# A change to a kernel

A Trainium2 kernel in raw Bass for eight cores. Each change is traced through the code before it is run; then its result is given, and at the end why.

## The inputs

From the reference program:

~~~python
kernel_name = 'mk_dlrm_tower_d1_rec_r8_fe93c4'
~~~

The reference program's inputs, by name, type and shape, before any split over the cores:

~~~text
dense_ctx: float32 [2048, 16]
ids: int32 [2048, 27]
tbl_0: float32 [1000, 128]
tbl_1: float32 [1250, 128]
tbl_2: float32 [1000, 128]
tbl_3: float32 [1000, 128]
tbl_4: float32 [12500, 128]
tbl_5: float32 [1250, 128]
tbl_6: float32 [1000, 128]
tbl_7: float32 [1000, 128]
tbl_8: float32 [12500, 128]
tbl_9: float32 [125000, 128]
tbl_10: float32 [12500, 128]
tbl_11: float32 [1000, 128]
tbl_12: float32 [1000, 128]
tbl_13: float32 [12500, 128]
tbl_14: float32 [12500, 128]
tbl_15: float32 [12500, 128]
tbl_16: float32 [1250, 128]
tbl_17: float32 [12500, 128]
tbl_18: float32 [1000, 128]
tbl_19: float32 [12500, 128]
tbl_20: float32 [1000, 128]
tbl_21: float32 [1000, 128]
tbl_22: float32 [1000, 128]
tbl_23: float32 [1000, 128]
tbl_24: float32 [12500, 128]
tbl_25: float32 [1000, 128]
tbl_26: float32 [1000, 128]
W_top1: float32 [367, 512]
b_top1: float32 [512]
W_top2: float32 [512, 256]
b_top2: float32 [256]
W_top3: float32 [256, 1]
~~~

## The kernel

This version passes the check below.

~~~python
from contextlib import ExitStack
import numpy as np
import concourse.bass as bass
from concourse import mybir
F32 = mybir.dt.float32
F32R = mybir.dt.float32r
I32 = mybir.dt.int32
ALU = mybir.AluOpType
ACT = mybir.ActivationFunctionType
P = 128
CORES = 8
BATCH = 2048
B = BATCH // CORES
HALVES = B // P
F = 27
D = 128
CTX = 16
H1, H2 = 512, 256
PAIRS = F * (F - 1) // 2
ROWS = 1000
CHUNKS = -(-ROWS // P)
ONE_HOT = (0, 2, 3, 6, 11, 12, 20, 21, 22, 23, 25, 26)
UNIT = 2
HOT_UNITS = len(ONE_HOT) // UNIT
RAW_SLOTS = 4
SPLIT_SLOTS = 4
HOT_SLOTS = 3
ACT_CHUNKS = (0, 2, 2, 1, 2, 2)
GATHERED = tuple(f for f in range(F) if f not in ONE_HOT)
SIZES = (4, 4, 4, 3)
assert sum(SIZES) == len(GATHERED)
ROW_ORDER = [(h, k) for h in range(HALVES) for k in range(len(SIZES))]
ROW_UNITS = [GATHERED[sum(SIZES[:k]):sum(SIZES[:k + 1])] for k in range(len(SIZES))]
COLUMNS = ONE_HOT + GATHERED
PACE = ((0, 0, 0, 0), (0, 0, 0, 0), (0, 1, 1, 1), (2, 2, 2),
        (3, 4, 4, 4), (5, 6, 6, 6), (7, 8, 8, 8), (9, 10, 10))
FS = 32
J = 4
DUPS = FS - F
COPIES = ((0, 32, 10, 0, 4), (1, 32, 14, 0, 4), (2, 32, 18, 0, 4), (3, F, 22, 0, 4))
OVER = ((2, 21, 5, 3, 1), (3, 21, 6, 0, 4), (0, 10, 21, 0, 4), (1, DUPS, 1, 0, 4), (2, 10, 25, 0, 2))
CTX_Q = 3
CTX_ROWS = slice(32 * CTX_Q + F, 32 * CTX_Q + FS)
CTX_J = J
CTX_PAD = DUPS * CTX_J - CTX
STRIP = P // 4
GROUPS = 8
BANKS = 8
X_BANKS = (0, 1)
GRAM_BANKS = (range(4, 8), range(0, 4))
L1_BANKS = (4, 5, 4, 5)
L2_BANKS = ((6, 7), (0, 1))
Y_BANK = 2
assert GROUPS * len(GRAM_BANKS[0]) == STRIP
ACT_SAMPLES = (0, 1)
DVE_SAMPLES = (2, 3)
T1 = H1 // P
T2 = H2 // P
W3_AT = T1 * H2
B1_AT = W3_AT + T2
B2_AT = B1_AT + T1
REST = B2_AT + T2
WHOLE_UNITS = 1
WHOLE = WHOLE_UNITS * UNIT
assert WHOLE <= RAW_SLOTS
FILLS = (("hot", 0), ("hot", 1), ("row", 0, 0), ("hot", 2), ("row", 0, 1), ("row", 0, 2), ("hot", 3),
         ("row", 0, 3), ("hot", 4), ("row", 1, 0), ("hot", 5), ("row", 1, 1), ("row", 1, 2), ("row", 1, 3))
def fills_of(h):
    return 1 + max(i for i, s in enumerate(FILLS) if s[0] == "hot" or s[1] <= h)
def build(nc, ids, hot_ids, ctx_t, tables, hot_tables, w1z, rest, out):
    ctx = ExitStack()
    with ctx:
        def sb(name, shape, dt=F32):
            return ctx.enter_context(nc.sbuf_tensor(name, shape, dt))
        def psum(name, shape):
            return ctx.enter_context(nc.psum_tensor(name, shape, F32))
        def sem(name):
            return ctx.enter_context(nc.semaphore(name))
        ident = sb("ident", [P, P])
        row_of = sb("row_of", [P, CHUNKS])
        minus_row = sb("minus_row", [P, CHUNKS])
        ids_sb = sb("ids_sb", [P, HALVES, F], I32)
        hot_ids_sb = sb("hot_ids_sb", [P, HOT_UNITS, UNIT * B], I32)
        raw = sb("raw", [P, RAW_SLOTS, CHUNKS * D])
        tab_hi = sb("tab_hi", [P, SPLIT_SLOTS, CHUNKS * D], F32R)
        tab_lo = sb("tab_lo", [P, SPLIT_SLOTS, CHUNKS * D], F32R)
        one_hot = sb("one_hot", [P, HOT_SLOTS, CHUNKS, UNIT * B], F32R)
        rows = sb("rows", [P, HALVES, len(GATHERED), D])
        x = sb("x", [P, B, FS])
        z = sb("z", [P, J, B])
        w1 = sb("w1", [P, J, H1])
        rest_sb = sb("rest_sb", [P, REST])
        h1 = sb("h1", [P, T1, B])
        h2 = sb("h2", [P, T2, B])
        y = sb("y", [1, B])
        banks = psum("banks", [P, BANKS, 512])
        y_ps = banks[0:1, Y_BANK, 0:B]
        def w2(k, c):
            return rest_sb[:, k * H2 + c * P:k * H2 + (c + 1) * P]
        def w3(c):
            return rest_sb[:, W3_AT + c:W3_AT + c + 1]
        def b1(t):
            return rest_sb[:, B1_AT + t:B1_AT + t + 1]
        def b2(c):
            return rest_sb[:, B2_AT + c:B2_AT + c + 1]
        ids_loaded = sem("ids_loaded")
        hot_ids_loaded = [sem(f"hot_ids_loaded{u}") for u in range(HOT_UNITS)]
        raw_loaded = [sem(f"raw_loaded{i}") for i in range(RAW_SLOTS)]
        w1_loaded = sem("w1_loaded")
        rest_loaded = sem("rest_loaded")
        ctx_loaded = sem("ctx_loaded")
        gathered = [[sem(f"gathered{h}_{k}") for k in range(len(SIZES))] for h in range(HALVES)]
        stored = sem("stored")
        ident_zero = sem("ident_zero")
        ident_done = sem("ident_done")
        row_done = sem("row_done")
        x_dups_done = sem("x_dups_done")
        oh_ready = sem("oh_ready")
        oh_act_ready = sem("oh_act_ready")
        distance_done = sem("distance_done")
        minus_row_done = sem("minus_row_done")
        hot_done = sem("hot_done")
        tab_hi_done = sem("tab_hi_done")
        tab_lo_done = sem("tab_lo_done")
        transposed = sem("transposed")
        x_out = sem("x_out")
        gram_ready = sem("gram_ready")
        z_under_act = sem("z_under_act")
        z_under_dve = sem("z_under_dve")
        z_act = sem("z_act")
        z_dve = sem("z_dve")
        l1_ready = sem("l1_ready")
        relu1_act = sem("relu1_act")
        relu1_dve = sem("relu1_dve")
        l2_ready = sem("l2_ready")
        relu2_act = sem("relu2_act")
        relu2_dve = sem("relu2_dve")
        y_ready = sem("y_ready")
        y_done = sem("y_done")
        def half(h):
            return slice(h * P, (h + 1) * P)
        def copy_pairs(engine, copy, h, samples, under, signal):
            src = banks[:, GRAM_BANKS[h][0]:GRAM_BANKS[h][-1] + 1, 0:GROUPS * 2 * F].rearrange(
                "p a (g e m) -> p e m a g", e=2, m=F)
            dst = z[:, :, half(h)].rearrange("p j (s a g) -> p s j a g", s=4, g=GROUPS)
            def place(s, rect):
                q, rows, column, j, n = rect
                return copy(dst[32 * q:32 * q + rows, s, j:j + n],
                            src[32 * s:32 * s + rows, s % 2, column:column + n])
            engine.wait_ge(gram_ready, h + 1)
            for s in samples:
                for rect in COPIES:
                    last = place(s, rect)
                last.then_inc(under, 1)
            for n, s in enumerate(samples):
                engine.wait_ge(under, len(samples) * h + n + 1)
                for rect in OVER:
                    last = place(s, rect)
            last.then_inc(signal, 1)
        block = ctx.enter_context(nc.Block())
        @block.sync
        def _(sp):
            def load_hot_ids(u):
                sp.dma_start(hot_ids_sb[:, u, :],
                             hot_ids[u:u + 1, :].to_broadcast([P, UNIT * B])).then_inc(hot_ids_loaded[u], 16)
            def load_table(i):
                before = i - RAW_SLOTS
                if 0 <= before < WHOLE:
                    sp.wait_ge(hot_done, before + 1)
                elif before >= 0:
                    sp.wait_ge(tab_lo_done, before - WHOLE + 1)
                sp.dma_start(raw[:, i % RAW_SLOTS, :], hot_tables[i, :, :]).then_inc(raw_loaded[i % RAW_SLOTS], 16)
            sp.dma_start(ids_sb[:, :, :], ids.rearrange("(h p) f -> p h f", p=P)).then_inc(ids_loaded, 16)
            load_hot_ids(0)
            for i in range(RAW_SLOTS):
                load_table(i)
                load_hot_ids(i + 1)
            load_hot_ids(5)
            sp.dma_start(z[CTX_ROWS, 0:CTX_J, :], ctx_t.rearrange("(r j) b -> r j b", j=CTX_J)).then_inc(ctx_loaded, 16)
            for i in range(RAW_SLOTS, len(ONE_HOT)):
                load_table(i)
            sp.dma_start(w1[:, :, :], w1z).then_inc(w1_loaded, 16)
            sp.dma_start(rest_sb[:, :], rest).then_inc(rest_loaded, 16)
            sp.wait_ge(y_done, 1)
            sp.dma_start(out.rearrange("b o -> o b"), y[:, :]).then_inc(stored, 16)
            sp.wait_ge(stored, 16)
        @block.gpsimd
        def _(pool):
            pool.memset(ident[:, :], 0.0).then_inc(ident_zero, 1)
            pool.wait_ge(ident_zero, 1)
            pool.affine_select(out=ident[:, :], in_=ident[:, :], compare_op=ALU.not_equal, fill=1.0,
                               base=0, pattern=[[-1, P]], channel_multiplier=1).then_inc(ident_done, 1)
            pool.iota(row_of[:, :], pattern=[[1, CHUNKS]], base=0, channel_multiplier=CHUNKS,
                      allow_small_or_imprecise_dtypes=True).then_inc(row_done, 1)
            pool.wait_ge(ids_loaded, 16)
            for portion, (h, k) in enumerate(ROW_ORDER):
                for f, tables_first in zip(ROW_UNITS[k], PACE[portion]):
                    if tables_first:
                        pool.wait_ge(hot_done, tables_first)
                    pool.indirect_dma_start(
                        out=rows[:, h, GATHERED.index(f), :], out_offset=None, in_=tables[f][:, :],
                        in_offset=bass.IndirectOffsetOnAxis(ap=ids_sb[:, h, f:f + 1], axis=0),
                    ).then_inc(gathered[h][k], 16)
        @block.vector
        def _(dve):
            def compare(u, chunks):
                dve.wait_ge(hot_ids_loaded[u], 16)
                if u >= HOT_SLOTS:
                    dve.wait_ge(hot_done, UNIT * (u - HOT_SLOTS + 1))
                for c in chunks:
                    dve.tensor_scalar(one_hot[:, u % HOT_SLOTS, c, :], hot_ids_sb[:, u, :],
                                      row_of[:, c:c + 1], None, ALU.is_equal).then_inc(oh_ready, 1)
            def split_table(i):
                dve.wait_ge(tab_hi_done, i - WHOLE + 1)
                slot = (i - WHOLE) % SPLIT_SLOTS
                dve.tensor_tensor(tab_lo[:, slot, :], raw[:, i % RAW_SLOTS, :], tab_hi[:, slot, :].bitcast(F32),
                                  ALU.subtract).then_inc(tab_lo_done, 1)
            def copy_dups():
                dve.wait_ge(x_out, FILLS.index(("hot", (DUPS - 1) // UNIT)) + 1)
                dve.tensor_copy(x[:, :, F:FS], x[:, :, 0:DUPS]).then_inc(x_dups_done, 1)
            def copy_z(h):
                copy_pairs(dve, dve.tensor_copy, h, DVE_SAMPLES, z_under_dve, z_dve)
            def relu1(h, t):
                if (h, t) == (0, 1):
                    dve.wait_ge(rest_loaded, 16)
                dve.wait_ge(l1_ready, T1 * h + t + 1)
                dve.tensor_scalar(h1[:, t, half(h)], banks[:, L1_BANKS[t], 0:P], b1(t), 0.0,
                                  ALU.add, ALU.max).then_inc(relu1_dve, 1)
            def relu2(h):
                dve.wait_ge(l2_ready, h + 1)
                dve.tensor_scalar(h2[:, 1, half(h)], banks[:, L2_BANKS[h][1], 0:P], b2(1), 0.0,
                                  ALU.add, ALU.max).then_inc(relu2_dve, 1)
            dve.wait_ge(row_done, 1)
            compare(0, range(8))
            compare(1, range(6))
            compare(2, range(6))
            split_table(2)
            split_table(3)
            compare(3, range(5))
            split_table(4)
            compare(3, range(5, 7))
            split_table(5)
            split_table(6)
            split_table(7)
            compare(4, range(6))
            split_table(8)
            split_table(9)
            compare(5, range(6))
            split_table(10)
            split_table(11)
            copy_dups()
            copy_z(0)
            copy_z(1)
            relu1(0, 1)
            relu1(0, 3)
            relu2(0)
            relu1(1, 1)
            relu1(1, 3)
            relu2(1)
            dve.wait_ge(y_ready, HALVES)
            dve.tensor_copy(y[:, :].rearrange("o (h i s) -> o h s i", h=HALVES, s=4),
                            y_ps.rearrange("o (h s i) -> o h s i", h=HALVES, s=4)).then_inc(y_done, 1)
        @block.scalar
        def _(act):
            act.wait_ge(row_done, 1)
            act.activation(minus_row[:, :], row_of[:, :], ACT.Copy, scale=-1.0).then_inc(minus_row_done, 1)
            def compare(u):
                act.wait_ge(minus_row_done, 1)
                act.wait_ge(hot_ids_loaded[u], 16)
                if u >= HOT_SLOTS:
                    act.wait_ge(hot_done, UNIT * (u - HOT_SLOTS + 1))
                chunks = range(CHUNKS - ACT_CHUNKS[u], CHUNKS)
                for c in chunks:
                    act.activation(one_hot[:, u % HOT_SLOTS, c, :], hot_ids_sb[:, u, :], ACT.Abs,
                                   bias=minus_row[:, c:c + 1]).then_inc(distance_done, 1)
                for n, c in enumerate(chunks):
                    act.wait_ge(distance_done, sum(ACT_CHUNKS[:u]) + n + 1)
                    at = one_hot[:, u % HOT_SLOTS, c, :]
                    act.activation(at, at.bitcast(F32), ACT.Relu, bias=1.0, scale=-1.0).then_inc(oh_act_ready, 1)
            def split_table(i):
                act.wait_ge(raw_loaded[i % RAW_SLOTS], 16 * (i // RAW_SLOTS + 1))
                if i - WHOLE >= SPLIT_SLOTS:
                    act.wait_ge(hot_done, i - SPLIT_SLOTS + 1)
                act.copy(tab_hi[:, (i - WHOLE) % SPLIT_SLOTS, :], raw[:, i % RAW_SLOTS, :]).then_inc(tab_hi_done, 1)
            def copy_x(unit, s0, ns, at):
                c = COLUMNS.index(unit[0])
                act.copy(x[:, s0:s0 + ns, c:c + len(unit)],
                         banks[:, X_BANKS[at % len(X_BANKS)], 0:len(unit) * ns].rearrange("p (f b) -> p b f", b=ns)
                         ).then_inc(x_out, 1)
            def copy_hot(u):
                act.wait_ge(hot_done, UNIT * (u + 1))
                copy_x(ONE_HOT[UNIT * u:UNIT * u + UNIT], 0, B, FILLS.index(("hot", u)))
            def copy_rows(h, k):
                act.wait_ge(transposed, ROW_ORDER.index((h, k)) + 1)
                copy_x(ROW_UNITS[k], h * P, P, FILLS.index(("row", h, k)))
            def copy_z(h):
                copy_pairs(act, act.copy, h, ACT_SAMPLES, z_under_act, z_act)
            def relu1(h, t):
                if (h, t) == (0, 0):
                    act.wait_ge(rest_loaded, 16)
                act.wait_ge(l1_ready, T1 * h + t + 1)
                act.activation(h1[:, t, half(h)], banks[:, L1_BANKS[t], 0:P], ACT.Relu,
                               bias=b1(t)).then_inc(relu1_act, 1)
            def relu2(h):
                act.wait_ge(l2_ready, h + 1)
                act.activation(h2[:, 0, half(h)], banks[:, L2_BANKS[h][0], 0:P], ACT.Relu,
                               bias=b2(0)).then_inc(relu2_act, 1)
            compare(1)
            compare(2)
            split_table(2)
            split_table(3)
            copy_hot(0)
            compare(3)
            split_table(4)
            split_table(5)
            copy_hot(1)
            split_table(6)
            copy_rows(0, 0)
            split_table(7)
            copy_hot(2)
            copy_rows(0, 1)
            split_table(8)
            copy_rows(0, 2)
            split_table(9)
            compare(4)
            copy_hot(3)
            copy_rows(0, 3)
            split_table(10)
            split_table(11)
            compare(5)
            copy_hot(4)
            copy_rows(1, 0)
            copy_hot(5)
            copy_rows(1, 1)
            copy_rows(1, 2)
            copy_rows(1, 3)
            copy_z(0)
            copy_z(1)
            relu1(0, 0)
            relu1(0, 2)
            relu2(0)
            relu1(1, 0)
            relu1(1, 2)
            relu2(1)
        @block.tensor
        def _(pe):
            def bank_free(fill):
                at = FILLS.index(fill)
                if at >= len(X_BANKS):
                    pe.wait_ge(x_out, at - len(X_BANKS) + 1)
                return banks[:, X_BANKS[at % len(X_BANKS)], :]
            def hot_unit(u):
                dst = bank_free(("hot", u))
                whole = u < WHOLE_UNITS
                for i in range(UNIT):
                    table = UNIT * u + i
                    slot = (table - WHOLE) % SPLIT_SLOTS
                    if whole:
                        pe.wait_ge(raw_loaded[table], 16)
                        parts = [raw[:, table, :]]
                    else:
                        pe.wait_ge(tab_lo_done, table - WHOLE + 1)
                        parts = [tab_hi[:, slot, :], tab_lo[:, slot, :]]
                    for c in range(CHUNKS):
                        if i == 0:
                            own = CHUNKS - ACT_CHUNKS[u]
                            if c < own:
                                pe.wait_ge(oh_ready, CHUNKS * u - sum(ACT_CHUNKS[:u]) + c + 1)
                            else:
                                pe.wait_ge(oh_act_ready, sum(ACT_CHUNKS[:u]) + c - own + 1)
                        hot = one_hot[:, u % HOT_SLOTS, c, i * B:(i + 1) * B]
                        if whole:
                            hot = hot.bitcast(F32)
                        for n, part in enumerate(parts):
                            last = pe.matmul(dst[:, i * B:(i + 1) * B], part[:, c * D:(c + 1) * D], hot,
                                             start=(c == n == 0), stop=(c == CHUNKS - 1 and n == len(parts) - 1))
                    last.then_inc(hot_done, 1)
            def row_unit(h, k):
                dst = bank_free(("row", h, k))
                if (h, k) == (0, 0):
                    pe.wait_ge(ident_done, 1)
                pe.wait_ge(gathered[h][k], 16 * len(ROW_UNITS[k]))
                for i, f in enumerate(ROW_UNITS[k]):
                    last = pe.transpose(dst[:, i * P:(i + 1) * P], rows[:, h, GATHERED.index(f), :], ident[:, :])
                last.then_inc(transposed, 1)
            def gram(h):
                pe.wait_ge(x_out, fills_of(h))
                if h == 0:
                    pe.wait_ge(x_dups_done, 1)
                for i in range(STRIP):
                    bank, at = GRAM_BANKS[h][i // GROUPS], i % GROUPS * 2 * F
                    for s in (0, 2):
                        s0 = h * P + 4 * i + s
                        last = pe.matmul(banks[32 * s:32 * s + 2 * FS, bank, at:at + 2 * F],
                                         x[:, s0:s0 + 2, :].rearrange("p b f -> p (b f)"), x[:, s0:s0 + 2, 0:F],
                                         start=True, stop=True)
                last.then_inc(gram_ready, 1)
            def wait_relu1(h, t):
                pe.wait_ge(relu1_dve if t % 2 else relu1_act, T1 // 2 * h + t // 2 + 1)
            def layer1(h, t):
                if (h, t) == (0, 0):
                    pe.wait_ge(w1_loaded, 16)
                    pe.wait_ge(ctx_loaded, 16)
                if t == 0:
                    pe.wait_ge(z_act, h + 1)
                    pe.wait_ge(z_dve, h + 1)
                if L1_BANKS[t] in L1_BANKS[:t]:
                    wait_relu1(h, t - 2)
                dst = banks[:, L1_BANKS[t], 0:P]
                for j in range(J):
                    last = pe.matmul(dst, w1[:, j, t * P:(t + 1) * P], z[:, j, half(h)],
                                     start=(j == 0), stop=(j == J - 1))
                last.then_inc(l1_ready, 1)
            def layer2(h, t):
                if (h, t) == (0, 0):
                    pe.wait_ge(rest_loaded, 16)
                wait_relu1(h, t)
                for c in range(T2):
                    last = pe.matmul(banks[:, L2_BANKS[h][c], 0:P], w2(t, c), h1[:, t, half(h)],
                                     start=(t == 0), stop=(t == T1 - 1))
                if t == T1 - 1:
                    last.then_inc(l2_ready, 1)
            def layer3(h):
                for c, done in enumerate((relu2_act, relu2_dve)):
                    pe.wait_ge(done, h + 1)
                    last = pe.matmul(y_ps[:, half(h)], w3(c), h2[:, c, half(h)], start=(c == 0), stop=(c == T2 - 1))
                last.then_inc(y_ready, 1)
            hot_unit(0)
            hot_unit(1)
            row_unit(0, 0)
            hot_unit(2)
            row_unit(0, 1)
            row_unit(0, 2)
            hot_unit(3)
            row_unit(0, 3)
            hot_unit(4)
            row_unit(1, 0)
            hot_unit(5)
            row_unit(1, 1)
            row_unit(1, 2)
            row_unit(1, 3)
            gram(0)
            gram(1)
            layer1(0, 0)
            layer1(0, 1)
            layer2(0, 0)
            layer1(0, 2)
            layer2(0, 1)
            layer1(0, 3)
            layer2(0, 2)
            layer2(0, 3)
            layer1(1, 0)
            layer1(1, 1)
            layer3(0)
            layer2(1, 0)
            layer1(1, 2)
            layer2(1, 1)
            layer1(1, 3)
            layer2(1, 2)
            layer2(1, 3)
            layer3(1)
def w1_rows():
    column = np.full((4, FS, J), -1)
    for q, rows, first, j, n in COPIES + OVER:
        column[q, :rows, j:j + n] = range(first, first + n)
    unused = PAIRS + CTX
    at = np.full((4, FS, J), unused)
    met = set()
    for cell in np.ndindex(*column.shape):
        a, b = sorted((COLUMNS[cell[1] % F], COLUMNS[column[cell]]))
        if column[cell] >= 0 and a != b and (a, b) not in met:
            met.add((a, b))
            at[cell] = a * F - a * (a + 1) // 2 + b - a - 1
    at[CTX_Q, F:FS, 0:CTX_J] = (PAIRS + np.arange(CTX + CTX_PAD).clip(max=CTX)).reshape(-1, CTX_J)
    assert sorted(at[at != unused]) == [*range(unused)]
    return at.reshape(P, J)
def by_strip(a):
    return a.reshape(len(a), -1, STRIP, 4).swapaxes(2, 3).reshape(len(a), -1)
def by_partition(a):
    return a.reshape(-1, P, a.shape[-1]).transpose(1, 0, 2).reshape(P, -1)
def kernel(**inputs):
    import concourse.bacc as bacc
    from concourse.bass_utils import run_bass_kernel_spmd as run
    nc = bacc.Bacc("TRN2", target_bir_lowering=False, num_devices=CORES)
    arrays = [{} for _ in range(CORES)]
    def given(name, of_core):
        for core in range(CORES):
            arrays[core]["in_" + name] = of_core[core]
        a = of_core[0]
        return nc.dram_tensor("in_" + name, a.shape, mybir.dt.from_np(a.dtype), kind="ExternalInput").ap()
    def repeated(name, a):
        return given(name, [np.ascontiguousarray(a)] * CORES)
    def split(name, a, axis, shape):
        return given(name, [np.ascontiguousarray(part).reshape(shape) for part in np.split(a, CORES, axis)])
    ids = np.asarray(inputs["ids"])
    w1 = np.asarray(inputs["W_top1"])
    padded = np.concatenate([w1, np.zeros((1, H1), w1.dtype)])
    rest = np.concatenate([by_partition(np.asarray(a).reshape(-1, n)) for a, n in (
        (inputs["W_top2"], H2), (inputs["W_top3"], 1), (inputs["b_top1"], 1), (inputs["b_top2"], 1))], 1)
    hot = [np.asarray(inputs[f"tbl_{f}"]) for f in ONE_HOT]
    pad = np.zeros((P * CHUNKS - ROWS, D), hot[0].dtype)
    hot_tables = np.stack([np.concatenate([t, pad]).reshape(P, CHUNKS * D) for t in hot])
    args = [split("ids", ids, 0, (B, F)),
            split("hot_ids", ids.T[list(ONE_HOT)], 1, (HOT_UNITS, UNIT * B)),
            split("ctx_t", by_strip(np.pad(np.asarray(inputs["dense_ctx"]).T, ((0, CTX_PAD), (0, 0)))), 1,
                  (CTX + CTX_PAD, B)),
            {f: repeated(f"tbl_{f}", inputs[f"tbl_{f}"]) for f in GATHERED},
            repeated("hot_tables", hot_tables), repeated("w1z", padded[w1_rows()]), repeated("rest", rest)]
    out = nc.dram_tensor("out_0", (B, 1), F32, kind="ExternalOutput").ap()
    build(nc, *args, out)
    r = run(nc, arrays, core_ids=list(range(CORES)))
    return np.concatenate([r.results[core]["out_0"] for core in range(CORES)])
~~~

## The check

Each version is built for the chip and then run in the instruction-level simulator with its race detector on. The run must end, and the outputs must be finite and agree with the reference within bounds. A version can fail by a data race, a semaphore race, a deadlock, NaN or inf, wrong values, a read of memory that it has not written, or a refusal by the build. The simulator fills memory that was never written with NaN and refuses most reads of bytes that still belong to an earlier tile.

## Change 1, to the kernel above

~~~diff
--- before.py
+++ after.py
@@ -48,9 +48,9 @@
 BANKS = 8
 X_BANKS = (0, 1)
 GRAM_BANKS = (range(4, 8), range(0, 4))
-L1_BANKS = (4, 5, 4, 5)
-L2_BANKS = ((6, 7), (0, 1))
-Y_BANK = 2
+L1_BANKS = GRAM_BANKS
+L2_BANKS = ((4, 5), (6, 7))
+Y_BANK = 0
 assert GROUPS * len(GRAM_BANKS[0]) == STRIP
 ACT_SAMPLES = (0, 1)
 DVE_SAMPLES = (2, 3)
@@ -181,7 +181,7 @@
                 load_table(i)
             sp.dma_start(w1[:, :, :], w1z).then_inc(w1_loaded, 16)
             sp.dma_start(rest_sb[:, :], rest).then_inc(rest_loaded, 16)
-            sp.wait_ge(y_done, 1)
+            sp.wait_ge(y_done, HALVES)
             sp.dma_start(out.rearrange("b o -> o b"), y[:, :]).then_inc(stored, 16)
             sp.wait_ge(stored, 16)
         @block.gpsimd
@@ -224,8 +224,12 @@
                 if (h, t) == (0, 1):
                     dve.wait_ge(rest_loaded, 16)
                 dve.wait_ge(l1_ready, T1 * h + t + 1)
-                dve.tensor_scalar(h1[:, t, half(h)], banks[:, L1_BANKS[t], 0:P], b1(t), 0.0,
+                dve.tensor_scalar(h1[:, t, half(h)], banks[:, L1_BANKS[h][t], 0:P], b1(t), 0.0,
                                   ALU.add, ALU.max).then_inc(relu1_dve, 1)
+            def copy_y(h):
+                dve.wait_ge(y_ready, h + 1)
+                dve.tensor_copy(y[:, half(h)].rearrange("o (i s) -> o i s", s=4),
+                                y_ps[:, half(h)].rearrange("o (s i) -> o i s", s=4)).then_inc(y_done, 1)
             def relu2(h):
                 dve.wait_ge(l2_ready, h + 1)
                 dve.tensor_scalar(h2[:, 1, half(h)], banks[:, L2_BANKS[h][1], 0:P], b2(1), 0.0,
@@ -253,13 +257,12 @@
             copy_z(1)
             relu1(0, 1)
             relu1(0, 3)
-            relu2(0)
             relu1(1, 1)
             relu1(1, 3)
+            relu2(0)
             relu2(1)
-            dve.wait_ge(y_ready, HALVES)
-            dve.tensor_copy(y[:, :].rearrange("o (h i s) -> o h s i", h=HALVES, s=4),
-                            y_ps.rearrange("o (h s i) -> o h s i", h=HALVES, s=4)).then_inc(y_done, 1)
+            copy_y(0)
+            copy_y(1)
         @block.scalar
         def _(act):
             act.wait_ge(row_done, 1)
@@ -299,7 +302,7 @@
                 if (h, t) == (0, 0):
                     act.wait_ge(rest_loaded, 16)
                 act.wait_ge(l1_ready, T1 * h + t + 1)
-                act.activation(h1[:, t, half(h)], banks[:, L1_BANKS[t], 0:P], ACT.Relu,
+                act.activation(h1[:, t, half(h)], banks[:, L1_BANKS[h][t], 0:P], ACT.Relu,
                                bias=b1(t)).then_inc(relu1_act, 1)
             def relu2(h):
                 act.wait_ge(l2_ready, h + 1)
@@ -338,9 +341,9 @@
             copy_z(1)
             relu1(0, 0)
             relu1(0, 2)
-            relu2(0)
             relu1(1, 0)
             relu1(1, 2)
+            relu2(0)
             relu2(1)
         @block.tensor
         def _(pe):
@@ -404,9 +407,7 @@
                 if t == 0:
                     pe.wait_ge(z_act, h + 1)
                     pe.wait_ge(z_dve, h + 1)
-                if L1_BANKS[t] in L1_BANKS[:t]:
-                    wait_relu1(h, t - 2)
-                dst = banks[:, L1_BANKS[t], 0:P]
+                dst = banks[:, L1_BANKS[h][t], 0:P]
                 for j in range(J):
                     last = pe.matmul(dst, w1[:, j, t * P:(t + 1) * P], z[:, j, half(h)],
                                      start=(j == 0), stop=(j == J - 1))
@@ -415,6 +416,8 @@
                 if (h, t) == (0, 0):
                     pe.wait_ge(rest_loaded, 16)
                 wait_relu1(h, t)
+                if (h, t) == (0, 0):
+                    wait_relu1(0, 1)
                 for c in range(T2):
                     last = pe.matmul(banks[:, L2_BANKS[h][c], 0:P], w2(t, c), h1[:, t, half(h)],
                                      start=(t == 0), stop=(t == T1 - 1))
@@ -443,21 +446,21 @@
             gram(1)
             layer1(0, 0)
             layer1(0, 1)
+            layer1(0, 2)
+            layer1(0, 3)
+            layer1(1, 0)
+            layer1(1, 1)
+            layer1(1, 2)
+            layer1(1, 3)
             layer2(0, 0)
-            layer1(0, 2)
             layer2(0, 1)
-            layer1(0, 3)
             layer2(0, 2)
             layer2(0, 3)
-            layer1(1, 0)
-            layer1(1, 1)
-            layer3(0)
             layer2(1, 0)
-            layer1(1, 2)
             layer2(1, 1)
-            layer1(1, 3)
             layer2(1, 2)
             layer2(1, 3)
+            layer3(0)
             layer3(1)
 def w1_rows():
     column = np.full((4, FS, J), -1)
~~~

### Trace

1. The diff, hunk by hunk.
 - Constants: `L1_BANKS = GRAM_BANKS`, so half 0 uses banks 4 to 7 and half 1 uses banks 0 to 3. `L2_BANKS` becomes (4, 5) and (6, 7). `Y_BANK` goes from 2 to 0.
 - SP: the output store waits `y_done` at 2 instead of 1.
 - DVE: `relu1` indexes `L1_BANKS[h][t]`. A new `copy_y(h)` reads `y_ps[:, half(h)]` and writes `y[:, half(h)]`. The order becomes four `relu1`, both `relu2`, `copy_y(0)`, `copy_y(1)`.
 - - ACT: the same index change, and `relu2(0)` moves after all the `relu1`.
 - PE: `layer1` loses its bank-reuse wait; `layer2(0, 0)` gains `wait_relu1(0, 1)`; the order becomes all layer1, all layer2, then `layer3(0)` and `layer3(1)`.

2. Layer1 outputs. `range(4, 8)[t]` gives 4, 5, 6, 7 and `range(0, 4)[t]` gives 0, 1, 2, 3, so the indices are legal. Does `layer1(0, 0)` write bank 4 while a z copy still reads it? `pe.wait_ge(z_act, h + 1)` and `pe.wait_ge(z_dve, h + 1)` at t = 0 require 1 and 1, and each signal rides on the last OVER copy of the engine. The gram banks of half 0 are 4 to 7, so they are read out by then. For half 1 the waits are for 2 and 2, and banks 0 to 3 are free. While `layer1(0, t)` runs, `copy_z(1)` reads banks 0 to 3 only. One point remains: the increment sits on the last copy, and earlier copies sit on the same queue. The Trainium skill's page "PSUM — Partial Sum Buffer" gives ScalarE and VectorE strict FIFO queues, so those earlier copies read before it.

3. The removed wait `if L1_BANKS[t] in L1_BANKS[:t]` guarded the reuse of banks 4 and 5 within one half. All eight (h, t) pairs now have their own bank, 4, 5, 6, 7, 0, 1, 2, 3, so no layer1 output replaces an unread one. `relu1(0, 0)` waits `l1_ready` at 1 and reads bank 4 while PE is in bank 5; `relu1(1, 3)` waits 8 and reads bank 3. No engine pair meets in a bank here.

4. Layer2 outputs. Half 0 writes banks 4 and 5, last read by `relu1(0, 0)` on ACT and `relu1(0, 1)` on DVE. Before `layer2(0, 0)`, `wait_relu1(0, 0)` waits `relu1_act` at 2·0 + 0 + 1 = 1, and the added `wait_relu1(0, 1)` waits `relu1_dve` at 1. Both readers have finished. Half 1 writes banks 6 and 7, last read by `relu1(0, 2)` and `relu1(0, 3)`. PE has already waited `relu1_act` at 2 in `layer2(0, 2)` and `relu1_dve` at 2 in `layer2(0, 3)`. Those reads precede `layer2(1, 0)`.

5. Relu counters after the reordering. DVE increments `relu1_dve` for (0,1), (0,3), (1,1), (1,3), giving 1, 2, 3, 4. The formula asks for 1, 2, 3, 4. ACT gives the same for even t. `l2_ready` is 1 after `layer2(0, 3)` and 2 after `layer2(1, 3)`, and `relu2(h)` waits h + 1. Does PE wait on something queued behind a PE result? `layer2(1, 3)` needs `relu1_dve` at 4, whose input is `l1_ready` at 8, issued before any layer2. No cycle arises. `relu2(0)` reads banks 4 and 5 while `layer2(1, *)` writes 6 and 7; these are disjoint.

6. Entry into bank 0 by layer3. Bank 0 was last read by `relu1(1, 0)` on ACT. PE passed `relu1_act` at 3 in `layer2(1, 0)`, before `layer3(0)`. So the first write of `y_ps` is ordered after that read.

7. The y accumulation groups. `layer3(0)` writes columns 0 to 127 of bank 0 on partition 0, with `start` at c = 0 and `stop` at c = 1. `layer3(1)` then writes columns 128 to 255 of the same bank, and its `start` clears bits only, not data. The first group is complete by then, so its sums stay. The numbers are not disturbed by the flags.

8. `copy_y` layout. `y_ps` half 0 seen as "(s i)" with s = 4 goes to `y` as "(i s)", which matches the old pattern with h taken outside. SP waits `y_done` at 2 and DVE increments once per copy, so both halves are written before the store.

9. Now the split of the copy itself. In the old code, `dve.wait_ge(y_ready, HALVES)` kept DVE out of the y bank until `layer3(1)` had finished. Now `copy_y(0)` waits only `y_ready` at 1, the increment of `layer3(0)`. Can `layer3(1)` be writing bank 0 at that time?
 - `layer3(1)`, c = 0, waits `relu2_act` at 2.
 - `layer3(1)`, c = 1, waits `relu2_dve` at 2, the increment of `relu2(1)` on DVE.
 - `copy_y(0)` is the next DVE instruction after `relu2(1)`.
 So completion of `relu2(1)` releases the PE matmul, and the same point on the DVE queue releases the copy. PE never waits on `y_done`, and `copy_y(0)` never waits on `y_ready` at 2.

10. Does timing or placement keep them apart? `layer3(0)` needs only `relu2_act` and `relu2_dve` at 1, so `y_ready` at 1 will usually be there when `relu2(1)` ends; then the copy and the c = 1 matmul begin nearly together. Columns 0 to 127 and 128 to 255 are different bytes, but each half is 512 bytes of one 2 KiB bank, both on partition 0 and so in quadrant 0. The Trainium skill's page "PSUM — Partial Sum Buffer" states that a TensorE write and a VectorE read in one bank and quadrant at once raise `PSUM_COLLISION`, disjoint columns included, and that the guard must be by bank and quadrant. No semaphore supplies that guard here.

11. The rest: `copy_y(1)` waits `y_ready` at 2, after all PE work, and is clean. PSUM and SBUF sizes do not change. Operands stay legal: DVE reads PSUM and writes SBUF.

12. Weighing. The bank reassignments of layers 1 and 2 are all closed by relu or z waits. The one open pair is `copy_y(0)` reading bank 0 against `layer3(1)` writing bank 0, unordered by any semaphore and released by one event. The values would come out right if accesses to disjoint columns were harmless, so the expected first failure is a PSUM bank conflict reported as a data race.

Verdict before the run: it fails with a data race (chance of passing: 10 in 100).

### Result

The version failed with a data race.

~~~text
PsumBankConflict: PSUM bank conflict (core 0): DVE READ(banks) and the earlier PE WRITE(banks) both use PSUM bank 0, partitions 0-31, and nothing orders them: the earlier instruction is PE instruction #386 and engine DVE is only synchronized with PE instructions through #384.
Prior Instruction I-983 :  PE Matmult wait:S[relu2_dve]>=2 out=[dt.float32@banks_set+128:[[4096, 1], [1, 128]]] in=[dt.float32@h2_set+384:[[512, 128], [1, 128]], dt.float32@rest_sb_set+1025:[[1032, 128], [1, 1]]] start_tensor_calc=False stop_tensor_calc=True tile_size=(128, 32) tile_position=(0, 0)  update:S[y_ready]++1
Current Instruction I-336 : DVE TensorCopy wait:S[y_ready]>=1 out=[dt.float32@y_set:[[256, 1], [1, 128]]] in=[dt.float32@banks_set:[[4096, 1], [1, 32], [32, 4]]]  update:S[y_done]++1
~~~

## Trying a fix

Steps 9 and 10 found this: PE #386 is `layer3(1)` at c = 1, the copy is `copy_y(0)`, and `y_ready` at 1 orders DVE only through #384. Separate banks per half remove the conflict and keep the split copy early, unlike a wait for both halves.

~~~diff
--- before.py
+++ after.py
@@ -51,5 +51,5 @@
 L1_BANKS = GRAM_BANKS
 L2_BANKS = ((4, 5), (6, 7))
-Y_BANK = 0
+Y_BANKS = (0, 1)
 assert GROUPS * len(GRAM_BANKS[0]) == STRIP
 ACT_SAMPLES = (0, 1)
@@ -95,5 +95,6 @@
         y = sb("y", [1, B])
         banks = psum("banks", [P, BANKS, 512])
-        y_ps = banks[0:1, Y_BANK, 0:B]
+        def y_ps(h):
+            return banks[0:1, Y_BANKS[h], 0:P]
         def w2(k, c):
             return rest_sb[:, k * H2 + c * P:k * H2 + (c + 1) * P]
@@ -230,5 +231,5 @@
                 dve.wait_ge(y_ready, h + 1)
                 dve.tensor_copy(y[:, half(h)].rearrange("o (i s) -> o i s", s=4),
-                                y_ps[:, half(h)].rearrange("o (s i) -> o i s", s=4)).then_inc(y_done, 1)
+                                y_ps(h).rearrange("o (s i) -> o i s", s=4)).then_inc(y_done, 1)
             def relu2(h):
                 dve.wait_ge(l2_ready, h + 1)
@@ -427,5 +428,5 @@
                 for c, done in enumerate((relu2_act, relu2_dve)):
                     pe.wait_ge(done, h + 1)
-                    last = pe.matmul(y_ps[:, half(h)], w3(c), h2[:, c, half(h)], start=(c == 0), stop=(c == T2 - 1))
+                    last = pe.matmul(y_ps(h), w3(c), h2[:, c, half(h)], start=(c == 0), stop=(c == T2 - 1))
                 last.then_inc(y_ready, 1)
             hot_unit(0)
~~~

`copy_y(0)` now reads bank 0 while `layer3(1)` writes bank 1. The new risk is entry into bank 1: its last reader is `relu1(1, 1)` on DVE, and PE passes `relu1_dve` at 3 in `layer2(1, 1)`, before `layer3(1)`. `copy_y(1)` waits for `y_ready` at 2. Shapes, counts and the PSUM total stay as they are. What remains is a fault that the first report hid, and none shows in the code. Chance of passing: 94 in 100.

The patched version passed the check.

The pass confirms that the simulator finds no two conflicting accesses to one y bank left unordered; the patched version was not run on a chip. The patch cures the fault by placement and adds no wait. It keeps the split copy and its overlap with `layer3(1)`, and its only cost is that y occupies two banks. Another place to mend is `layer3(1)`, where PE could wait for `y_done` at 1.

## Why change 1 failed

The rule that decides the case goes by bank and 32-partition quadrant, not by column; it stands in the Trainium skill's PSUM page and in the message. Before the change, `dve.wait_ge(y_ready, HALVES)` held DVE off the y bank, then bank 2. The page measured a TensorE write overlapping a VectorE read there as `PSUM_COLLISION`, mostly with wrong data read; this kernel on a chip is not run.

The trace in hindsight. The trace's verdict was right, by the right cause; steps 9 and 10 decided it. Recounted and holding: L1 banks 4 to 7 and 0 to 3; `relu1_dve` and `relu1_act` 1 to 4 in the order asked for; `l2_ready` 1 and 2; each y half 128 × 4 = 512 bytes. The pass settles for the simulator the doubts closed in steps 2 to 5, since those layer 1 and layer 2 lines stand unchanged in the patched version. It does not test step 7, since there the two y halves no longer share a bank. Step 10's view that the two start nearly together is timing, and no run measured it.

To carry over. When one late PSUM evacuation is split into per-part copies, check whether the parts share a bank and quadrant: each copy's wait must also cover the matmuls of the later parts, or those matmuls must wait for the copy, or each part needs its own bank or quadrant.
